# A change to a kernel

A Trainium2 kernel in raw Bass. Each change is traced through the code before it is run; then its result is given, and at the end why.

## The inputs

The reference program's inputs, by name, type and shape:

~~~text
x: float32 [2, 64, 64, 128]
L0_conv_w_qkv: float32 [128, 384]
L0_conv_b_qkv: float32 [384]
L0_conv_rpb: float32 [4, 13, 13]
L0_conv_w_proj: float32 [128, 128]
L0_conv_b_proj: float32 [128]
L1_attn_W: float32 [384, 128]
L1_attn_b: float32 [384]
L1_ffn_W: float32 [128, 128]
L1_ffn_V: float32 [128, 128]
L1_ffn_gamma: float32 [128]
L1_ffn_beta: float32 [128]
~~~

## The kernel

This version passes the check below. Parts that the changes do not touch are left out, as marked.

~~~python
import concourse.bass as bass
from concourse import mybir
from contextlib import ExitStack
def neighborhood_attention_linear_attention_rnn_kernel(
    nc: bass.Bass,
    x: bass.AP,
    w_qkv: bass.AP,
    b_qkv: bass.AP,
    rpb: bass.AP,
    w_proj: bass.AP,
    b_proj: bass.AP,
    attn_w: bass.AP,
# ... lines 13 to 22 left out
):
# ... lines 24 to 27 left out
    AX = mybir.AxisListType
    ds = bass.ds
    B, H, W, C = 2, 64, 64, 128
    NH, K = 4, 7
    HD = C // NH
    SCALE = HD ** -0.5
    PAD = K // 2
    HP, WP = H + 2 * PAD, W + 2 * PAD
    T = H * W
    NT = B * T // 128
# ... lines 38 to 51 left out
    GN_EPS, LN_EPS, BN_EPS, DEN_EPS = 1e-5, 1e-5, 1e-5, 1e-6
    G = 512
    NG = B * T // G
    GB = T // G
    GR = G // W
    TG = G // 128
    CH = 128
    L = T // CH
    WARM = 12
    COLS = B * CH
    CG = G // L
    AGREE = 2.0 ** -21
# ... lines 64 to 67 left out
    def tile(a, t):
        return a[:, bass.ds(t, 1), :].rearrange("p t c -> p (t c)")
    def wait(e, s, value):
        if not isinstance(value, int) or value > 0:
            e.wait_ge(s, value)
    with ExitStack() as whole:
        def tensors(stack):
            return lambda name, shape, dt=f32: stack.enter_context(nc.sbuf_tensor(name, shape, dt))
        def banks(stack):
            return lambda name, shape: stack.enter_context(nc.psum_tensor(name, shape, f32))
        def sem(name):
# ... lines 79 to 84 stand in the diff
        ident = sb("ident", [128, 128])
        ln_stats = sb("ln_stats", [128, NT, 6])
        ln_diff = sb("ln_diff", [128, NT])
        ln_var = sb("ln_var", [128, NT])
        ln_std = sb("ln_std", [128, NT])
        ln_mean = sb("ln_mean", [128, NT])
        ln_rstd = sb("ln_rstd", [128, NT])
        weights1 = sb("weights1", [128, 5, C])
        weights1_t = sb("weights1_t", [128, 5, C])
        attn_wt, ffn_wt, v_t = weights1_t[:, 0:3, :], weights1_t[:, 3, :], weights1_t[:, 4, :]
        attn_bqk = sb("attn_bqk", [128, 2])
        attn_bv = sb("attn_bv", [128, C])
        tri = sb("tri", [128, 128])
        gamma_c = sb("gamma_c", [128, 1])
        beta_c = sb("beta_c", [128, 1])
        weights1_in = sem("weights1_in")
        weights1_turned = sem("weights1_turned")
# ... lines 102 to 107 stand in the diff
        LN_STEPS = 9
        def layernorm_vector(dve, norm, part):
            step, before, t = ln_step[norm], part * LN_STEPS, (EARLY, LATE)[part]
            me, mo = ln_stats[:, t, 1], ln_stats[:, t, 4]
            se, so = ln_stats[:, t, 2], ln_stats[:, t, 5]
            diff, mean, var, std, rstd = ln_diff[:, t], ln_mean[:, t], ln_var[:, t], ln_std[:, t], ln_rstd[:, t]
            nc.vector.tensor_tensor(diff, me, mo, ALU.subtract).then_inc(step, 1)
            nc.vector.tensor_tensor(mean, me, mo, ALU.add).then_inc(step, 1)
            nc.vector.tensor_tensor(var, se, so, ALU.add).then_inc(step, 1)
            dve.wait_ge(step, before + 3)
            nc.vector.tensor_tensor(diff, diff, diff, ALU.mult).then_inc(step, 1)
            nc.vector.tensor_scalar(var, var, 1.0 / C, LN_EPS, ALU.mult, ALU.add).then_inc(step, 1)
            nc.vector.tensor_scalar(mean, mean, 0.5, None, ALU.mult).then_inc(step, 1)
            dve.wait_ge(step, before + 6)
            nc.vector.scalar_tensor_tensor(out=var, in0=diff, scalar=0.25, in1=var,
                                           op0=ALU.mult, op1=ALU.add).then_inc(step, 1)
            dve.wait_ge(ln_root[norm], part + 1)
            nc.vector.reciprocal(rstd, std).then_inc(step, 1)
            dve.wait_ge(step, before + 8)
            nc.vector.scalar_tensor_tensor(out=ln_diff[:, t], in0=mean, scalar=-1.0, in1=rstd,
                                           op0=ALU.mult, op1=ALU.mult).then_inc(step, 1)
        def layernorm_scalar(act, norm, part):
            t = (EARLY, LATE)[part]
            act.wait_ge(ln_step[norm], part * LN_STEPS + 7)
            nc.scalar.activation(ln_std[:, t], ln_var[:, t], ACT.Sqrt).then_inc(ln_root[norm], 1)
        with ExitStack() as layer0:
# ... lines 134 to 160 left out
            with ExitStack() as stage:
                sb = tensors(stage)
                pb = banks(stage)
# ... lines 164 to 218 left out
                with nc.Block() as block:
                    @block.sync
                    def _(sp):
# ... lines 222 to 249 left out
                    def _(act):
                        act.sem_inc(xt_ready, 2)
                        nc.scalar.preload_act_table(ACT.Identity)
                        with act.Fori(0, NG // 2) as r:
                            for s in range(2):
                                act.wait_ge(transposed, r * 2 + (s + 1))
                                nc.scalar.activation(x_t[:, ds(r * (2 * G) + s * G, G)], ps_t[s][:],
                                                     ACT.Identity).then_inc(xt_ready, 1)
                        nc.scalar.preload_act_table(ACT.Sqrt)
                        act.wait_ge(gn_step, 5)
                        nc.scalar.activation(gstd[:], gsq[:], ACT.Sqrt).then_inc(gn_root, 1)
                        nc.scalar.preload_act_table(ACT.Identity)
                    @block.tensor
                    def _(pe):
# ... lines 264 to 277 left out
                    def _(dve):
# ... lines 279 to 312 left out
                    def _(pool):
                        pool.dma_start(wqkv[:], w_qkv).then_inc(weights_in, 16)
                        pool.dma_start(gm[:], group_mean).then_inc(weights_in, 16)
                        pool.dma_start(bqk[:, 0:1], column(b_qkv[0:C])).then_inc(weights_in, 16)
                        pool.dma_start(bqk[:, 1:2], column(b_qkv[C:2 * C])).then_inc(weights_in, 16)
                        pool.dma_start(bv[:], row(b_qkv[2 * C:3 * C]).partition_broadcast(128)).then_inc(weights_in, 16)
                        nc.gpsimd.memset(zeros[:], 0.0).then_inc(zero_set, 1)
                        for b in range(B):
                            for edge in (slice(0, PAD), slice(HP - PAD, HP)):
                                nc.gpsimd.memset(k_map[:, b, edge, :], 0.0).then_inc(k_border_set, 1)
                            for edge in (slice(0, PAD), slice(WP - PAD, WP)):
                                nc.gpsimd.memset(k_map[:, b, PAD:PAD + H, edge], 0.0).then_inc(k_border_set, 1)
                with nc.Block() as block:
                    @block.gpsimd
                    def _(pool):
# ... lines 328 to 353 left out
                    def _(pe):
# ... lines 355 to 468 left out
            with ExitStack() as stage:
# ... lines 470 to 509 left out
                with nc.Block() as block:
                    @block.gpsimd
                    def _(pool):
                        pool.wait_ge(bp_in, 16)
                        for n in range(STRIPS):
                            for g in range(2):
                                pool.wait_ge(exponentiated, n * SC + (g + 1) * NH)
                                nc.gpsimd.tensor_copy(probs_rest[:, n % 2, g, :].rearrange("p (h k) -> p h k", h=NH),
                                                      probs[:, n % 2, g, :, FIRST:KEYS]).then_inc(gathered, 1)
                            pool.wait_ge(res_in, n // 2 * 16 + 16)
                            nc.gpsimd.tensor_tensor(res[:, n * ST:(n + 1) * ST, :], res[:, n * ST:(n + 1) * ST, :],
                                                    bp[:].unsqueeze(1).broadcast_to([128, ST, C]), ALU.add)\
                                .then_inc(bias_added, 1)
# ... lines 523 to 691 left out
                    def _(act):
                        def exponential(n, g, heads):
                            for h in heads:
                                act.wait_ge(biased, n * SC + g * NH + h + 1)
                                nc.scalar.activation(probs[:, n % 2, g, h, :], probs[:, n % 2, g, h, :], ACT.Exp,
                                                     bias=negmax[:, n % 2, g, h:h + 1], scale=-1.0)\
# ... lines 698 to 726 left out
        with ExitStack() as stage:
            sb = tensors(stage)
            pb = banks(stage)
            z = sb("z", [128, 2, TG, C])
            z_t = sb("z_t", [128, 2, G])
# ... lines 732 to 740 left out
            ps_z = pb("ps_z", [128, TG, 128])
# ... lines 742 to 744 left out
            ps_w = pb("ps_w", [128, TG, 128])
# ... lines 746 to 749 left out
            z_ready = sem("z_ready")
            z_turned = sem("z_turned")
            z_out = sem("z_out")
# ... lines 753 to 769 left out
            res_ready = sem("res_ready")
# ... lines 771 to 792 left out
            with nc.Block() as block:
                @block.gpsimd
                def _(pool):
# ... lines 796 to 807 left out
                    def step(g, s):
                        if not is_last(g):
                            combine(g + 1, 1 - s)
                    steps(pool, lambda: None, step)
                @block.tensor
                def _(pe):
# ... lines 814 to 830 left out
                    def ahead():
# ... lines 832 to 834 left out
                    def step(g, s):
# ... lines 836 to 861 left out
                        for i in range(TG):
                            if i == TG - 1 and not is_first(g):
                                pe.wait_ge(res_ready, g * TG - (TG - 2))
# ... lines 865 to 867 left out
                    def outputs(g, s):
                        pe.wait_ge(w_masked, g + 2)
                        pe.wait_ge(kv_step, g * (TG + 1) + (TG + 1))
                        pe.wait_ge(res_ready, g * TG + 1)
# ... lines 872 to 879 left out
                def _(act):
                    act.sem_inc(qk_read, 2)
                    act.sem_inc(k_out2, 1)
                    def normalise(g, s):
                        for i in range(TG):
                            t = g * TG + i
                            last = nc.scalar.activation(z[:, s, i, :], tile(res, t), ACT.Identity,
                                                        bias=z_shift[:, ds(t, 1)], scale=ln_rstd[:, ds(t, 1)])
                        last.then_inc(z_ready, 1)
                    def copy_z(g, s):
                        act.wait_ge(z_turned, g + 1)
                        nc.scalar.activation(z_t[:, s, :], ps_z[:].rearrange("p t c -> p (t c)"), ACT.Copy)\
                            .then_inc(z_out, 1)
# ... lines 893 to 899 left out
                    def ahead():
                        copy_z(0, 0)
                        layernorm_scalar(act, 0, 1)
                        nc.scalar.preload_act_table(ACT.Exp)
                        normalise(1, 1)
                        exponentials(0, 0)
                        act.wait_ge(ln_step[0], 2 * LN_STEPS)
                    def step(g, s):
                        if not is_last(g):
                            copy_z(g + 1, 1 - s)
                        act.wait_ge(k_turned, g + 1)
                        nc.scalar.activation(k_tok[:, s], ps_z[:], ACT.Copy).then_inc(k_out2, 1)
                        if not is_last(g):
                            exponentials(g + 1, 1 - s)
                        if not is_last(g, 2):
                            normalise(g + 2, s)
# ... lines 916 to 921 stand in the diff
                        last = nc.vector.tensor_scalar(z[:, 0, i, :], res[:, i, :], ln_mean[:, i:i + 1],
                                                       ln_rstd[:, i:i + 1], ALU.subtract, ALU.mult)
                    last.then_inc(z_ready, 1)
                    layernorm_vector(dve, 0, 1)
                    dve.wait_ge(one_set, 1)
                    dve.sem_inc(w_masked, 1)
                    dve.sem_inc(res_ready, 1)
                    dve.sem_inc(k_ready, 2)
                    nc.vector.memset(kv[:, 1, TG, :], 0.0).then_inc(kv_zeroed, 1)
                    dve.wait_ge(kv_zeroed, 1)
                    def combine(g, s):
                        dve.wait_ge(qk_read, g * 2 + 4)
                        nc.vector.scalar_tensor_tensor(out=qk_t[:, s, 1, :], in0=expo[:, s, 1, :], scalar=1.0,
                                                       in1=relu[:, s, 1, :], op0=ALU.min, op1=ALU.add)\
# ... lines 936 to 941 left out
                    def outputs(g):
                        dve.wait_ge(n_made, g + 2)
                        nc.vector.tensor_scalar(den[:, 0:3], ps_n[:, 0:3 * KVC]
                                                .rearrange("p (t c) -> p t c", c=KVC)[:, :, C],
                                                DEN_EPS, None, ALU.add).then_inc(den_ready, 1)
# ... lines 947 to 949 left out
                        nc.vector.reciprocal(den[:], den[:]).then_inc(den_ready, 1)
                        dve.wait_ge(den_ready, g * 3 + 3)
                        for i in reversed(range(TG)):
                            t = g * TG + i
                            nc.vector.scalar_tensor_tensor(out=tile(res, t), in0=n_bank(i)[:, 0:C],
                                                           scalar=den[:, i:i + 1], in1=tile(res, t),
                                                           op0=ALU.mult, op1=ALU.add).then_inc(res_ready, 1)
                    def statistics(g):
                        dve.wait_ge(res_ready, g * TG + (TG + 1))
                        for i in range(TG):
                            t = g * TG + i
                            nc.vector.bn_stats(tile(ln_stats, t), tile(res, t)).then_inc(stats_ready, 1)
                    def step(g, s):
# ... lines 963 to 984 left out
                    def ahead():
                        dve.wait_ge(qk_read, 3)
                        nc.vector.scalar_tensor_tensor(out=qk_t[:, 0, 0, :], in0=expo[:, 0, 0, :], scalar=1.0,
                                                       in1=relu[:, 0, 0, :], op0=ALU.min, op1=ALU.add)\
                            .then_inc(q_ready, 1)
                        combine(0, 0)
                        values(0, 0)
                    steps(dve, ahead, step, new_batch)
                    dve.wait_ge(z_ready, NG)
                    dve.wait_ge(stats_ready, EARLY.stop)
                    layernorm_vector(dve, 1, 0)
                    outputs(NG - 1)
# ... lines 997 to 1007 stand in the diff
            bstd = sb("bstd", [128, 1])
# ... lines 1009 to 1024 stand in the diff
            wx_read = sem("wx_read")
            bn_step = sem("bn_step")
# ... lines 1027 to 1309 stand in the diff
    import numpy as np
    size, k, qr, qc = 64, 7, 4, 8
    kr, kc = qr + k - 1, qc + k - 1
    def inside(first, n, keys):
        at = first + np.arange(n)
        start = np.clip(at - k // 2, 0, size - k)
        key = first - k // 2 + np.arange(keys)
        return (key[None] >= start[:, None]) & (key[None] < start[:, None] + k)
    rows = [inside(f, qr, kr) for f in (0, qr, size - qr)]
    cols = [inside(f, qc, kc) for f in (0, qc, size - qc)]
# ... lines 1320 to 1349 left out
~~~

## The check

Each version is built for the chip and then run in the instruction-level simulator with its race detector on. The run must end, and the outputs must be finite and agree with the reference within bounds. A version can fail by a data race, a semaphore race, a deadlock, NaN or inf, wrong values, a read of memory that it has not written, or a refusal by the build. The simulator fills memory that was never written with NaN and refuses most reads of bytes that still belong to an earlier tile. The race detector takes semaphore waits and drains, with what follows from them, as order. Queue order serves between TensorE's matmuls and transposes, except in the row-tile case below; on another engine it does not order a compute instruction's write after an earlier compute instruction's read, whatever the distance. It also counts as data races, when nothing orders them, two engines on one PSUM bank and 32-partition quadrant, reads included; two matmuls from different row tiles of one tiling mode into one bank and quadrant; and two Pool instructions in which different Q7 cores both read or both write the same 16 partitions, the cores being counted from each operand's start partition. A wait on an engine's compute instruction covers its earlier compute instructions. Most reads of SBUF or PSUM bytes last written under another tensor's name are refused, padding included.

## Change 1, to the kernel above

~~~diff
--- before.py
+++ after.py
@@ -79,6 +79,7 @@
             return whole.enter_context(nc.semaphore(name))
         v_map = nc.dram_tensor("v_map", (B, H, WP, VC), f32, kind="Internal").ap()
         v_windows = nc.dram_tensor("v_windows", (B, NB, HP, KC * VC), f32, kind="Internal").ap()
+        t_map = nc.dram_tensor("t_map", (B * T, C), f32, kind="Internal").ap()
         rpb_pad = nc.dram_tensor("rpb_pad", (NH, 2 * K - 1, KC + QC - 1), f32, kind="Internal").ap()
         sb = tensors(whole)
         res = sb("res", [128, NT, C])
@@ -102,6 +103,11 @@
         weights1_ready = sem("weights1_ready")
         x_tok = x.rearrange("b h w c -> (b h w) c").rearrange("(t p) c -> p t c", p=128)
         out_tok = out.rearrange("b h w c -> (b h w) c").rearrange("(t p) c -> p t c", p=128)
+        t_tok = t_map.rearrange("(t p) c -> p t c", p=128)
+        t_chunks = t_map.rearrange("(b p s) c -> p b s c", p=CH, s=L)
+        out_chunks = out.rearrange("b h w c -> (b h w) c").rearrange("(b p s) c -> p b s c", p=CH, s=L)
+        t_stored = sem("t_stored")
+        chunked_in = sem("chunked_in")
         EARLY, LATE = slice(0, NT - TG), slice(NT - TG, NT)
         ln_step = [sem(f"ln_step{i}") for i in range(2)]
         ln_root = [sem(f"ln_root{i}") for i in range(2)]
@@ -916,6 +922,14 @@
                     steps(act, ahead, step)
                     nc.scalar.preload_act_table(ACT.Sqrt)
                     layernorm_scalar(act, 1, 0)
+                @block.sync
+                def _(sp):
+                    for g in range(NG):
+                        sp.wait_ge(res_ready, g * TG + (TG + 1))
+                        sp.dma_start(t_tok[:, g * TG:(g + 1) * TG, :], res[:, g * TG:(g + 1) * TG, :])\
+                            .then_inc(t_stored, 16)
+                        if g == GB:
+                            sp.wait_ge(t_stored, GB * 16)
                 @block.vector
                 def _(dve):
                     for i in range(TG):
@@ -997,11 +1011,14 @@
                     statistics(NG - 1)
         with ExitStack() as stage:
             sb = tensors(stage)
+            pb = banks(stage)
             w_scaled = sb("w_scaled", [128, C])
             wn_t = sb("wn_t", [128, C])
             z = sb("z4", [128, 2, TG, C])
             z_t = sb("z4_t", [128, L, COLS])
+            chunked = sb("chunked", [128, B, L, C])
             states = sb("states", [128, L, COLS])
+            y_out = res[:].rearrange("p (b s) c -> p b s c", s=L)
             bstats = sb("bstats", [128, NG, 6])
             bmv = sb("bmv", [128, 2])
             bvar = sb("bvar", [128, 1])
@@ -1009,16 +1026,20 @@
             bscale = sb("bscale", [128, 1])
             bshift = sb("bshift", [128, 1])
             warm = sb("warm", [128, B, 2, CH])
-            start = sb("start", [128, B, CH])
+            begun = sb("begun", [128, B, CH + 1])
             latest = sb("latest", [128, B, 2, CH])
             gap = sb("gap", [128, B, CH])
             worst = sb("worst", [128, 1])
             worst_all = sb("worst_all", [1, 1])
             apart = sb("apart", [1, 1], i32)
             one_state = sb("one_state", [128, B])
-            z_ready = sem("z4_ready")
+            one_out = sb("one_out", [128, C])
+            ps_r = [[pb(f"ps_r{b}{i}", [128, CH]) for i in range(2)] for b in range(B)]
+            ps_a = [pb(f"ps_a{i}", [128, TG, 128]) for i in range(2)]
+            ps_x = [pb(f"ps4_x{i}", [128, G]) for i in range(2)]
+            ps_w, ps_1 = ps_x[0][:, 0:C], ps_x[1]
             z_ready_v = sem("z4_ready_v")
-            HALVES = TG // 2
+            z_ready_p = sem("z4_ready_p")
             z_turned = sem("z4_turned")
             z_out = sem("z4_out")
             wx_made = sem("wx_made")
@@ -1027,283 +1048,237 @@
             bn_root = sem("bn_root")
             wn_turned = sem("wn_turned")
             wn_ready = sem("wn_ready")
-            with ExitStack() as stage4:
-                pb = banks(stage4)
-                ps_z = [pb(f"ps4_z{i}", [128, TG, 128]) for i in range(2)]
-                ps_x = [pb(f"ps4_x{i}", [128, G]) for i in range(2)]
-                ps_w = pb("ps4_w", [128, C])
-                with nc.Block() as block:
-                    @block.tensor
-                    def _(pe):
-                        def turn(g, s):
-                            pe.wait_ge(z_ready, g + 1)
-                            pe.wait_ge(z_ready_v, g + 1)
-                            pe.wait_ge(z_out, g + 1)
-                            for i in range(TG):
-                                last = nc.tensor.transpose(ps_z[s][:, i, :], z[:, s, i, :], ident[:])
-                            last.then_inc(z_turned, 1)
-                        def product(g, s):
-                            pe.wait_ge(z_out, g + 3)
-                            pe.wait_ge(wx_read, g + 1)
-                            nc.tensor.matmul(ps_x[s][:], ffn_wt, z_t[:, :, ds(g * CG, CG)], start=True, stop=True)\
-                                .then_inc(wx_made, 1)
-                        turn(0, 0)
-                        with pe.Fori(0, NG // 2 - 1) as r:
-                            turn(r * 2 + 1, 1)
-                            product(r * 2, 0)
-                            turn(r * 2 + 2, 0)
-                            product(r * 2 + 1, 1)
-                        turn(NG - 1, 1)
-                        product(NG - 2, 0)
-                        product(NG - 1, 1)
-                        pe.wait_ge(bn_step, 4)
-                        nc.tensor.transpose(ps_w[:], w_scaled[:], ident[:]).then_inc(wn_turned, 1)
-                    @block.scalar
-                    def _(act):
-                        act.sem_inc(z_out, 2)
-                        def normalise(g, s):
-                            for i in range(HALVES):
-                                t = g * TG + i
-                                last = nc.scalar.activation(z[:, s, i, :], tile(res, t), ACT.Identity,
-                                                            bias=ln_diff[:, ds(t, 1)], scale=ln_rstd[:, ds(t, 1)])
-                            last.then_inc(z_ready, 1)
-                        normalise(0, 0)
-                        layernorm_scalar(act, 1, 1)
-                        normalise(1, 1)
-                        act.wait_ge(ln_step[1], 2 * LN_STEPS)
-                        def copy_z(g, s):
-                            act.wait_ge(z_turned, g + 1)
-                            nc.scalar.activation(z_t[:, :, ds(g * CG, CG)].rearrange("p s c -> p c s"),
-                                                 ps_z[s][:].rearrange("p t (c s) -> p (t c) s", s=L), ACT.Copy)\
-                                .then_inc(z_out, 1)
-                        with act.Fori(0, NG // 2 - 1) as r:
-                            for s in range(2):
-                                copy_z(r * 2 + s, s)
-                                normalise(r * 2 + (s + 2), s)
-                        copy_z(NG - 2, 0)
-                        copy_z(NG - 1, 1)
-                        nc.scalar.preload_act_table(ACT.Sqrt)
-                        act.wait_ge(bn_step, 2)
-                        nc.scalar.activation(bstd[:], bvar[:], ACT.Sqrt).then_inc(bn_root, 1)
-                        nc.scalar.preload_act_table(ACT.Sigmoid)
-                        act.wait_ge(wn_turned, 1)
-                        nc.scalar.activation(wn_t[:], ps_w[:], ACT.Copy).then_inc(wn_ready, 1)
-                    @block.vector
-                    def _(dve):
-                        dve.sem_inc(wx_read, 2)
-                        def normalise(g, s):
-                            for i in range(HALVES, TG):
-                                t = g * TG + i
-                                last = nc.vector.tensor_scalar(z[:, s, i, :], tile(res, t),
-                                                               ln_mean[:, ds(t, 1)], ln_rstd[:, ds(t, 1)],
-                                                               ALU.subtract, ALU.mult)
-                            last.then_inc(z_ready_v, 1)
-                        def statistics(g, s):
-                            dve.wait_ge(wx_made, g + 1)
-                            nc.vector.bn_stats(tile(bstats, g), ps_x[s][:]).then_inc(wx_read, 1)
-                        normalise(0, 0)
-                        normalise(1, 1)
-                        layernorm_vector(dve, 1, 1)
-                        dve.wait_ge(ln_step[1], 2 * LN_STEPS)
-                        with dve.Fori(0, NG // 2 - 1) as r:
-                            for s in range(2):
-                                dve.wait_ge(z_turned, r * 2 + (s + 1))
-                                normalise(r * 2 + (s + 2), s)
-                                statistics(r * 2 + s, s)
-                        statistics(NG - 2, 0)
-                        statistics(NG - 1, 1)
-                        dve.wait_ge(wx_read, NG + 2)
-                        nc.vector.bn_aggr(bmv[:], bstats[:].rearrange("p g s -> p (g s)")).then_inc(bn_step, 1)
-                        dve.wait_ge(bn_step, 1)
-                        nc.vector.tensor_scalar(bvar[:], bmv[:, 1:2], BN_EPS, None, ALU.add).then_inc(bn_step, 1)
-                        dve.wait_ge(bn_root, 1)
-                        nc.vector.reciprocal(bscale[:], bstd[:]).then_inc(bn_step, 1)
-                        dve.wait_ge(bn_step, 3)
-                        nc.vector.tensor_scalar(w_scaled[:], weights1[:, 3, :], bscale[:], gamma_c[:],
-                                                ALU.mult, ALU.mult)\
-                            .then_inc(bn_step, 1)
-                        nc.vector.scalar_tensor_tensor(out=bshift[:], in0=bmv[:, 0:1], scalar=bscale[:],
-                                                       in1=gamma_c[:], op0=ALU.mult, op1=ALU.mult).then_inc(bn_step, 1)
-                        dve.wait_ge(bn_step, 5)
-                        nc.vector.tensor_tensor(bshift[:], beta_c[:], bshift[:], ALU.subtract).then_inc(bn_step, 1)
-            middling = sem("middling")
+            constants_set = sem("constants_set")
+            warm_made = [sem(f"warm_made{b}") for b in range(B)]
             warmed = [sem(f"warmed{b}") for b in range(B)]
-            warm_made = [sem(f"warm_made{b}") for b in range(B)]
-            started = sem("started")
             step_made = [sem(f"step_made{b}") for b in range(B)]
             step_done = [sem(f"step_done{b}") for b in range(B)]
-            kept = [sem(f"kept{b}") for b in range(B)]
+            y_turned = sem("y_turned")
+            y_added = sem("y_added")
+            y_stored = sem("y_stored")
             seam_step = sem("seam_step")
             gap_turned = sem("gap_turned")
             apart_set = sem("apart_set")
             single_made = sem("single_made")
             single_done = sem("single_done")
             single_start = sem("single_start")
-            with ExitStack() as stage5:
-                pb = banks(stage5)
-                ps_r = [[pb(f"ps_r{b}{i}", [128, 512]) for i in range(2)] for b in range(B)]
-                ps_1 = pb("ps_one", [128, 512])
-                UW, U, UA = 6, 10, 16
-                assert WARM % UW == 0 and (L - 2) % U == 0 and L % UA == 0
-                def half(a, t, b):
-                    return tile(a, t)[:, b * CH:(b + 1) * CH]
-                with nc.Block() as block:
-                    @block.tensor
-                    def _(pe):
-                        def step(b, s, x_cols, y, ahead, made):
-                            nc.tensor.matmul(ps_r[b][s][:, 0:CH], wn_t[:], x_cols, start=True, stop=False)
-                            pe.wait_ge(*ahead)
-                            nc.tensor.matmul(ps_r[b][s][:, 0:CH], v_t, y, start=False, stop=True).then_inc(made, 1)
-                        pe.wait_ge(middling, 1)
-                        with pe.Fori(0, WARM // UW) as r:
-                            for u in range(UW):
-                                for b in range(B):
-                                    step(b, u % 2, half(z_t, r * UW + (u + L - WARM), b), warm[:, b, u % 2, :],
-                                         (warmed[b], r * UW + (u + 1)), warm_made[b])
+            UW, U = 6, 10
+            assert WARM % UW == 0 and UW % 2 == 0 and (L - 2) % U == 0 and U % 2 == 0
+            V_TILES = 2
+            ENDS = [s for s in range(L) if s % 4 == 3 and s < L - 4] + [L - 3, L - 2, L - 1]
+            def half(a, t, b):
+                return tile(a, t)[:, b * CH:(b + 1) * CH]
+            def normalise(e, i, tiles, ready):
+                e.wait_ge(ln_step[1], LN_STEPS * (2 if i == NG - 1 else 1))
+                if i >= 2:
+                    e.wait_ge(z_turned, i - 1)
+                for k in tiles:
+                    t = i * TG + k
+                    last = e.tensor_scalar(z[:, i % 2, k, :], res[:, t, :], ln_mean[:, t:t + 1],
+                                           ln_rstd[:, t:t + 1], ALU.subtract, ALU.mult)
+                last.then_inc(ready, 1)
+            with nc.Block() as block:
+                @block.sync
+                def _(sp):
+                    sp.dma_start(chunked[:, 0], t_chunks[:, 0]).then_inc(chunked_in, 16)
+                    sp.wait_ge(t_stored, NG * 16)
+                    sp.wait_ge(chunked_in, 16)
+                    sp.dma_start(chunked[:, 1], t_chunks[:, 1]).then_inc(chunked_in, 16)
+                    first = 0
+                    for s in ENDS:
+                        sp.wait_ge(y_added, 2 + s + 1)
+                        sp.dma_start(out_chunks[:, :, first:s + 1, :], y_out[:, :, first:s + 1, :])\
+                            .then_inc(y_stored, 16)
+                        first = s + 1
+                @block.gpsimd
+                def _(pool):
+                    nc.gpsimd.memset(warm[:, :, 0, :], 0.5).then_inc(constants_set, 1)
+                    nc.gpsimd.memset(begun[:], 0.0).then_inc(constants_set, 1)
+                    for i in range(NG):
+                        normalise(nc.gpsimd, i, range(V_TILES, TG), z_ready_p)
+                @block.tensor
+                def _(pe):
+                    def turn(g, s):
+                        pe.wait_ge(z_ready_v, g + 1)
+                        pe.wait_ge(z_ready_p, g + 1)
+                        pe.wait_ge(z_out, g + 1)
+                        for i in range(TG):
+                            last = nc.tensor.transpose(ps_a[s][:, i, :], z[:, s, i, :], ident[:])
+                        last.then_inc(z_turned, 1)
+                    def product(g, s):
+                        pe.wait_ge(z_out, g + 3)
+                        pe.wait_ge(wx_read, g + 1)
+                        nc.tensor.matmul(ps_x[s][:], ffn_wt, z_t[:, :, ds(g * CG, CG)], start=True, stop=True)\
+                            .then_inc(wx_made, 1)
+                    turn(0, 0)
+                    with pe.Fori(0, NG // 2 - 1) as r:
+                        turn(r * 2 + 1, 1)
+                        product(r * 2, 0)
+                        turn(r * 2 + 2, 0)
+                        product(r * 2 + 1, 1)
+                    turn(NG - 1, 1)
+                    product(NG - 2, 0)
+                    product(NG - 1, 1)
+                    pe.wait_ge(bn_step, 4)
+                    nc.tensor.transpose(ps_w, w_scaled[:], ident[:]).then_inc(wn_turned, 1)
+                    def step(b, s, x_cols, y, ahead, made):
+                        nc.tensor.matmul(ps_r[b][s][:], wn_t[:], x_cols, start=True, stop=False)
+                        pe.wait_ge(*ahead)
+                        nc.tensor.matmul(ps_r[b][s][:], v_t, y, start=False, stop=True).then_inc(made, 1)
+                    def turn_state(b, s):
+                        nc.tensor.transpose(ps_a[s][:, b, :], latest[:, b, s, :], ident[:]).then_inc(y_turned, 1)
+                    pe.wait_ge(wn_ready, 1)
+                    pe.wait_ge(constants_set, 2)
+                    with pe.Fori(0, WARM // UW) as r:
+                        for u in range(UW):
+                            for b in range(B):
+                                step(b, u % 2, half(z_t, r * UW + (u + L - WARM), b), warm[:, b, u % 2, :],
+                                     (warmed[b], r * UW + (u + 1)), warm_made[b])
+                    for b in range(B):
+                        step(b, 0, half(z_t, 0, b), begun[:, b, 0:CH], (warmed[b], WARM + 1), step_made[b])
+                    for b in range(B):
+                        step(b, 1, half(z_t, 1, b), latest[:, b, 0, :], (step_done[b], 1), step_made[b])
+                        turn_state(b, 0)
+                    with pe.Fori(0, (L - 2) // U) as r:
+                        for u in range(U):
+                            for b in range(B):
+                                step(b, u % 2, half(z_t, r * U + (u + 2), b), latest[:, b, 1 - u % 2, :],
+                                     (step_done[b], r * U + (u + 2)), step_made[b])
+                                if b == 0:
+                                    pe.wait_ge(y_added, r * U + (u + 2))
+                                turn_state(b, 1 - u % 2)
+                    pe.wait_ge(y_added, L)
+                    for b in range(B):
+                        pe.wait_ge(step_done[b], L)
+                        turn_state(b, (L - 1) % 2)
+                    pe.wait_ge(seam_step, 2)
+                    nc.tensor.transpose(ps_1[0:1, 0:128], worst[:], ident[:]).then_inc(gap_turned, 1)
+                @block.scalar
+                def _(act):
+                    act.sem_inc(z_out, 2)
+                    layernorm_scalar(act, 1, 1)
+                    with act.Fori(0, NG // 2) as r:
+                        for s in range(2):
+                            act.wait_ge(z_turned, r * 2 + (s + 1))
+                            nc.scalar.activation(z_t[:, :, ds(r * (2 * CG) + s * CG, CG)].rearrange("p s c -> p c s"),
+                                                 ps_a[s][:].rearrange("p t (c s) -> p (t c) s", s=L), ACT.Copy)\
+                                .then_inc(z_out, 1)
+                    nc.scalar.preload_act_table(ACT.Sqrt)
+                    act.wait_ge(bn_step, 2)
+                    nc.scalar.activation(bstd[:], bvar[:], ACT.Sqrt).then_inc(bn_root, 1)
+                    nc.scalar.preload_act_table(ACT.Sigmoid)
+                    act.wait_ge(wn_turned, 1)
+                    nc.scalar.activation(wn_t[:], ps_w, ACT.Copy).then_inc(wn_ready, 1)
+                    act.wait_ge(bn_step, 6)
+                    act.wait_ge(constants_set, 2)
+                    for b in range(B):
+                        act.sem_inc(warmed[b], 1)
+                    for k in range(WARM):
                         for b in range(B):
-                            pe.wait_ge(warmed[b], WARM + 1)
-                            step(b, 0, z_t[:, 0, b * CH:(b + 1) * CH], start[:, b, :], (started, 1), step_made[b])
+                            act.wait_ge(warm_made[b], k + 1)
+                            to = warm[:, b, 1 - k % 2, :] if k < WARM - 1 else begun[:, b, 1:CH + 1]
+                            nc.scalar.activation(to, ps_r[b][k % 2][:], ACT.Sigmoid, bias=bshift[:])\
+                                .then_inc(warmed[b], 1)
+                    for s in range(L):
                         for b in range(B):
-                            step(b, 1, z_t[:, 1, b * CH:(b + 1) * CH], latest[:, b, 0, :],
-                                 (step_done[b], 1), step_made[b])
-                        with pe.Fori(0, (L - 2) // U) as r:
-                            for u in range(U):
-                                for b in range(B):
-                                    step(b, u % 2, half(z_t, r * U + (u + 2), b), latest[:, b, 1 - u % 2, :],
-                                         (step_done[b], r * U + (u + 2)), step_made[b])
-                        pe.wait_ge(seam_step, 3)
-                        nc.tensor.transpose(ps_1[0:1, 0:128], worst[:], ident[:]).then_inc(gap_turned, 1)
-                    @block.scalar
-                    def _(act):
+                            act.wait_ge(step_made[b], s + 1)
+                            nc.scalar.activation(latest[:, b, s % 2, :], ps_r[b][s % 2][:], ACT.Sigmoid,
+                                                 bias=bshift[:]).then_inc(step_done[b], 1)
+                @block.vector
+                def _(dve):
+                    dve.sem_inc(wx_read, 2)
+                    def statistics(g, s):
+                        dve.wait_ge(wx_made, g + 1)
+                        nc.vector.bn_stats(tile(bstats, g), ps_x[s][:]).then_inc(wx_read, 1)
+                    normalise(nc.vector, 0, range(V_TILES), z_ready_v)
+                    normalise(nc.vector, 1, range(V_TILES), z_ready_v)
+                    layernorm_vector(dve, 1, 1)
+                    for g in range(NG):
+                        if g + 2 < NG:
+                            normalise(nc.vector, g + 2, range(V_TILES), z_ready_v)
+                        statistics(g, g % 2)
+                    dve.wait_ge(wx_read, NG + 2)
+                    nc.vector.bn_aggr(bmv[:], bstats[:].rearrange("p g s -> p (g s)")).then_inc(bn_step, 1)
+                    dve.wait_ge(bn_step, 1)
+                    nc.vector.tensor_scalar(bvar[:], bmv[:, 1:2], BN_EPS, None, ALU.add).then_inc(bn_step, 1)
+                    dve.wait_ge(bn_root, 1)
+                    nc.vector.reciprocal(bscale[:], bstd[:]).then_inc(bn_step, 1)
+                    dve.wait_ge(bn_step, 3)
+                    nc.vector.tensor_scalar(w_scaled[:], weights1[:, 3, :], bscale[:], gamma_c[:],
+                                            ALU.mult, ALU.mult)\
+                        .then_inc(bn_step, 1)
+                    nc.vector.scalar_tensor_tensor(out=bshift[:], in0=bmv[:, 0:1], scalar=bscale[:],
+                                                   in1=gamma_c[:], op0=ALU.mult, op1=ALU.mult).then_inc(bn_step, 1)
+                    dve.wait_ge(bn_step, 5)
+                    nc.vector.tensor_tensor(bshift[:], beta_c[:], bshift[:], ALU.subtract).then_inc(bn_step, 1)
+                    dve.sem_inc(y_added, 2)
+                    dve.wait_ge(chunked_in, 16 * B)
+                    for s in range(L):
+                        dve.wait_ge(y_turned, B * (s + 1))
+                        nc.vector.tensor_tensor(y_out[:, :, s, :], ps_a[s % 2][:, 0:B, :], chunked[:, :, s, :], ALU.add)\
+                            .then_inc(y_added, 1)
+                    for b in range(B):
+                        dve.wait_ge(step_done[b], L)
+                    nc.vector.tensor_tensor(gap[:], latest[:, :, (L - 1) % 2, :], begun[:, :, 1:CH + 1], ALU.subtract)\
+                        .then_inc(seam_step, 1)
+                    dve.wait_ge(seam_step, 1)
+                    nc.vector.tensor_reduce(worst[:], gap[:].rearrange("p b c -> p (b c)"), AX.X, ALU.max,
+                                            apply_absolute_value=True).then_inc(seam_step, 1)
+                    dve.wait_ge(gap_turned, 1)
+                    nc.vector.tensor_reduce(worst_all[:], ps_1[0:1, 0:128], AX.X, ALU.max).then_inc(seam_step, 1)
+                    dve.wait_ge(seam_step, 3)
+                    nc.vector.tensor_scalar(apart[:], worst_all[:], AGREE, None, ALU.is_gt).then_inc(apart_set, 1)
+            with nc.Block() as block:
+                @block.sync
+                def _(sp):
+                    sp.wait_ge(y_stored, 16 * len(ENDS))
+                @block.tensor
+                def _(pe):
+                    flag = pe.alloc_register("pe_apart")
+                    pe.reg_load(flag, apart[0:1, 0:1])
+                    with pe.If_ne(flag, 0):
+                        pe.wait_ge(single_start, 1)
+                        with pe.Fori(0, CH) as c:
+                            with pe.Fori(0, L) as i:
+                                cols = z_t[:, ds(i, 1), :].rearrange("p s (b c) -> p (s b) c", b=B)[:, :, ds(c, 1)]\
+                                    .rearrange("p b c -> p (b c)")
+                                pe.wait_ge(single_done, c * L + i + 1)
+                                nc.tensor.matmul(ps_1[:, 0:B], wn_t[:], cols, start=True, stop=False)
+                                nc.tensor.matmul(ps_1[:, 0:B], v_t, one_state[:], start=False, stop=True)\
+                                    .then_inc(single_made, 1)
                         for b in range(B):
-                            act.sem_inc(warmed[b], 1)
-                        with act.Fori(0, WARM // UW) as r:
-                            for u in range(UW):
-                                for b in range(B):
-                                    act.wait_ge(warm_made[b], r * UW + (u + 1))
-                                    nc.scalar.activation(warm[:, b, 1 - u % 2, :], ps_r[b][u % 2][:, 0:CH], ACT.Sigmoid,
-                                                         bias=bshift[:]).then_inc(warmed[b], 1)
-                        with act.Fori(0, L // UA) as r:
-                            for u in range(UA):
-                                for b in range(B):
-                                    act.wait_ge(kept[b], r * UA + (u + 1))
-                                    act.wait_ge(step_made[b], r * UA + (u + 1))
-                                    nc.scalar.activation(latest[:, b, u % 2, :], ps_r[b][u % 2][:, 0:CH],
-                                                         ACT.Sigmoid, bias=bshift[:]).then_inc(step_done[b], 1)
-                    @block.vector
-                    def _(dve):
-                        nc.vector.memset(warm[:, :, 0, :], 0.5).then_inc(middling, 1)
-                        nc.vector.memset(start[:], 0.0).then_inc(seam_step, 1)
+                            for s in range(L):
+                                pe.wait_ge(single_done, T + 1 + b * L + s)
+                                nc.tensor.matmul(ps_1[:, 0:128], states[:, s, b * CH:(b + 1) * CH], ident[:],
+                                                 start=True, stop=False)
+                                nc.tensor.matmul(ps_1[:, 0:128], ident[:], chunked[:, b, s, :], start=False, stop=True)\
+                                    .then_inc(single_made, 1)
+                @block.scalar
+                def _(act):
+                    flag = act.alloc_register("act_apart")
+                    act.reg_load(flag, apart[0:1, 0:1])
+                    with act.If_ne(flag, 0):
+                        act.wait_ge(single_start, 1)
+                        act.sem_inc(single_done, 1)
+                        with act.Fori(0, CH) as c:
+                            with act.Fori(0, L) as i:
+                                act.wait_ge(single_made, c * L + i + 1)
+                                cols = states[:, ds(i, 1), :].rearrange("p s (b c) -> p (s b) c", b=B)\
+                                    [:, :, ds(c, 1)].rearrange("p b c -> p (b c)")
+                                nc.scalar.activation(cols, ps_1[:, 0:B], ACT.Sigmoid, bias=bshift[:])
+                                nc.scalar.activation(one_state[:], ps_1[:, 0:B], ACT.Sigmoid, bias=bshift[:])\
+                                    .then_inc(single_done, 1)
                         for b in range(B):
-                            dve.wait_ge(warmed[b], WARM + 1)
-                        dve.wait_ge(seam_step, 1)
-                        nc.vector.tensor_copy(start[:, :, 1:CH], warm[:, :, 0, 0:CH - 1]).then_inc(started, 1)
-                        for b in range(B):
-                            dve.sem_inc(kept[b], 2)
-                        with dve.Fori(0, L // UA) as r:
-                            for u in range(UA):
-                                for b in range(B):
-                                    dve.wait_ge(step_done[b], r * UA + (u + 1))
-                                    nc.vector.tensor_copy(half(states, r * UA + u, b), latest[:, b, u % 2, :])\
-                                        .then_inc(kept[b], 1)
-                        for b in range(B):
-                            dve.wait_ge(kept[b], L + 2)
-                        nc.vector.tensor_tensor(gap[:], states[:, L - 1, :].rearrange("p (b c) -> p b c", b=B),
-                                                warm[:, :, 0, :], ALU.subtract).then_inc(seam_step, 1)
-                        dve.wait_ge(seam_step, 2)
-                        nc.vector.tensor_reduce(worst[:], gap[:].rearrange("p b c -> p (b c)"), AX.X, ALU.max,
-                                                apply_absolute_value=True).then_inc(seam_step, 1)
-                        dve.wait_ge(gap_turned, 1)
-                        nc.vector.tensor_reduce(worst_all[:], ps_1[0:1, 0:128], AX.X, ALU.max).then_inc(seam_step, 1)
-                        dve.wait_ge(seam_step, 4)
-                        nc.vector.tensor_scalar(apart[:], worst_all[:], AGREE, None, ALU.is_gt).then_inc(apart_set, 1)
-                with nc.Block() as block:
-                    @block.tensor
-                    def _(pe):
-                        flag = pe.alloc_register("pe_apart")
-                        pe.reg_load(flag, apart[0:1, 0:1])
-                        with pe.If_ne(flag, 0):
-                            pe.wait_ge(single_start, 1)
-                            with pe.Fori(0, CH) as c:
-                                with pe.Fori(0, L) as i:
-                                    cols = z_t[:, ds(i, 1), :].rearrange("p s (b c) -> p (s b) c", b=B)[:, :, ds(c, 1)]\
-                                        .rearrange("p b c -> p (b c)")
-                                    pe.wait_ge(single_done, c * L + i + 1)
-                                    nc.tensor.matmul(ps_1[:, 0:B], wn_t[:], cols, start=True, stop=False)
-                                    nc.tensor.matmul(ps_1[:, 0:B], v_t, one_state[:], start=False, stop=True)\
-                                        .then_inc(single_made, 1)
-                    @block.scalar
-                    def _(act):
-                        flag = act.alloc_register("act_apart")
-                        act.reg_load(flag, apart[0:1, 0:1])
-                        with act.If_ne(flag, 0):
-                            act.wait_ge(single_start, 1)
-                            act.sem_inc(single_done, 1)
-                            with act.Fori(0, CH) as c:
-                                with act.Fori(0, L) as i:
-                                    act.wait_ge(single_made, c * L + i + 1)
-                                    cols = states[:, ds(i, 1), :].rearrange("p s (b c) -> p (s b) c", b=B)\
-                                        [:, :, ds(c, 1)].rearrange("p b c -> p (b c)")
-                                    nc.scalar.activation(cols, ps_1[:, 0:B], ACT.Sigmoid, bias=bshift[:])
-                                    nc.scalar.activation(one_state[:], ps_1[:, 0:B], ACT.Sigmoid, bias=bshift[:])\
-                                        .then_inc(single_done, 1)
-                    @block.vector
-                    def _(dve):
-                        nc.vector.memset(one_state[:], 0.0).then_inc(single_start, 1)
-            with ExitStack() as stage6:
-                pb = banks(stage6)
-                sb = tensors(stage6)
-                YS = 4
-                y_t = sb("y_t", [128, YS, CG, L])
-                OS = 8
-                y_out = sb("y_out", [128, OS, TG, C])
-                ps_y = [pb(f"ps6_y{i}", [128, TG, 128]) for i in range(YS)]
-                y_ready = sem("y_ready")
-                y_turned = sem("y_turned")
-                y_added = sem("y_added")
-                y_stored = [sem(f"y_stored{i}") for i in range(OS)]
-                with nc.Block() as block:
-                    @block.scalar
-                    def _(act):
-                        act.sem_inc(y_turned, YS)
-                        with act.Fori(0, NG // YS) as r:
-                            for s in range(YS):
-                                act.wait_ge(y_turned, r * YS + (s + 1))
-                                nc.scalar.activation(
-                                    y_t[:, s], states[:, :, ds(r * (YS * CG) + s * CG, CG)]
-                                    .rearrange("p s c -> p c s"), ACT.Copy).then_inc(y_ready, 1)
-                    @block.tensor
-                    def _(pe):
-                        with pe.Fori(0, NG // YS) as r:
-                            for s in range(YS):
-                                pe.wait_ge(y_ready, r * YS + (s + 1))
-                                pe.wait_ge(y_added, r * YS + (s + 1))
-                                flat = y_t[:, s].rearrange("p c s -> p (c s)")
-                                for i in range(TG):
-                                    last = nc.tensor.transpose(ps_y[s][:, i, :], flat[:, i * 128:(i + 1) * 128],
-                                                               ident[:])
-                                last.then_inc(y_turned, 1)
-                    @block.vector
-                    def _(dve):
-                        dve.sem_inc(y_added, YS)
-                        with dve.Fori(0, NG // OS) as r:
-                            for s in range(OS):
-                                dve.wait_ge(y_turned, r * OS + (s + YS + 1))
-                                dve.wait_ge(y_stored[s], r * 16 + 16)
-                                nc.vector.tensor_tensor(y_out[:, s], ps_y[s % YS][:],
-                                                        res[:, ds(r * (OS * TG) + s * TG, TG), :], ALU.add)\
-                                    .then_inc(y_added, 1)
-                    @block.sync
-                    def _(sp):
-                        for s in range(OS):
-                            sp.sem_inc(y_stored[s], 16)
-                        with sp.Fori(0, NG // OS) as r:
-                            for s in range(OS):
-                                sp.wait_ge(y_added, r * OS + (s + YS + 1))
-                                sp.dma_start(out_tok[:, ds(r * (OS * TG) + s * TG, TG), :], y_out[:, s])\
-                                    .then_inc(y_stored[s], 16)
-                        for s in range(OS):
-                            sp.wait_ge(y_stored[s], 16 * (NG // OS + 1))
+                            for s in range(L):
+                                act.wait_ge(single_made, T + 1 + b * L + s)
+                                act.wait_ge(y_stored, 16 * (len(ENDS) + b * L + s))
+                                nc.scalar.activation(one_out[:], ps_1[:, 0:128], ACT.Copy).then_inc(single_done, 1)
+                                act.wait_ge(single_done, T + 2 + b * L + s)
+                                nc.scalar.dma_start(out_chunks[:, b, s, :], one_out[:]).then_inc(y_stored, 16)
+                        act.wait_ge(y_stored, 16 * (len(ENDS) + B * L))
+                @block.vector
+                def _(dve):
+                    nc.vector.memset(one_state[:], 0.0).then_inc(single_start, 1)
 _INS = ["x", "L0_conv_w_qkv", "L0_conv_b_qkv", "L0_conv_rpb", "L0_conv_w_proj", "L0_conv_b_proj",
         "L1_attn_W", "L1_attn_b", "L1_ffn_W", "L1_ffn_V", "L1_ffn_gamma", "L1_ffn_beta"]
 def _window_mask():
~~~

### Trace

1. The hunks, in order.
 - DRAM `t_map` (8192 x 128).
 - Views `t_tok`, `t_chunks`, `out_chunks`; semaphores `t_stored`, `chunked_in`.
 - A new sync body in the attention block stores `res` to `t_map` in 16 DMAs.
 - The tail stage now holds its PSUM banks itself. It adds `chunked`, makes `y_out` a view of `res`, and turns `start` into `begun` [128, B, 129]. It adds `one_out`, `ps_r`, `ps_a` and `ps_x`, with `ps_w` and `ps_1` as slices of `ps_x`.
 - Three stages merge into one block plus a fallback block. Normalise is split between VectorE and Pool; `states` is written only in the fallback.

2. Constants. NG = 8192/512 = 16, GB = 8, TG = 4, L = 32, CG = 16, NT = 64 = B*L. The `y_out` view (b s) therefore fits `res`. A row p, b, s of `out_chunks` is token b*4096 + p*32 + s, and `t_chunks` uses the same order.

3. The new stores. For each g, SP waits `res_ready >= g*TG + 5`. With the initial increment of 1 and four per group, that means group g's outputs are all in `res`. The source is complete, and nothing printed in that block writes those tiles again.

4. The pacing of the stores. Trip g = 0 issues store 0 with +16 on `t_stored`; trips 1 to 7 do the same, for 128 promised. Trip g = 8 first issues store 8, and only then reaches `if g == GB: sp.wait_ge(t_stored, GB * 16)`, a wait for 128. Can 128 be reached without store 0 having landed? Nine stores of 16 make 144 possible, and no earlier wait on `t_stored` retires any of them. Stores 1 to 8 alone give 8 * 16 = 128. Mixtures of partial counts give it too.

5. Does the SP queue close that? The Trainium skill's DMA page says completion is not FIFO per issuing engine. It also says that two DMAs in flight on one semaphore let a wait pass before the earlier one has landed. The `res_ready` wait before store 8 orders it after VectorE's work, not after any earlier store. In practice the earlier stores have had a group's time each, but no wait records it. So the wait for 128 can be met by different sets of increments.

6. What rests on that wait? In the tail block SP starts with `sp.dma_start(chunked[:, 0], t_chunks[:, 0])`, with no `t_stored` wait in front; `sp.wait_ge(t_stored, NG * 16)` comes after it. Batch 0 covers stores 0 to 7, so the wait for 128 is its only printed cover. Block ends order the engines; nothing printed shows them retiring DMAs. Batch 1 is covered by the total of 256, which only all sixteen stores can reach.

7. Normalise. `normalise` waits `ln_step[1] >= 9`, met by part 0 at the end of the attention block, and 18 for i = 15. For i = 2 it waits `z_turned >= 1`, so turn 0 has read slot 0; for i = 15 it waits 14, so turn 13 has read slot 1. VectorE takes tiles 0 and 1, Pool tiles 2 and 3. Every Pool operand starts at partition 0, so each core stays on its own partitions. Pool touches SBUF only.

8. Could the turn and product loops lock? `turn(2)` needs `z_out >= 3` (2 initial plus copy 0) and both ready counts at 3. VectorE makes group 2 at g = 0, before `statistics(0)`. `product(13)` needs `wx_read >= 14`, which is statistics 0 to 11. VectorE's normalise of group 15 waits for turn 13, issued before `product(13)`. No cycle.

9. PSUM. `ps_r` names four tensors, `ps_a` two and `ps_x` two. `ps_a` and `ps_x` fill 2 KiB each; `ps_r` is 512 B each. The Trainium skill does not say how the raw allocator places short tensors. One bank each makes exactly eight, which the reuse of `ps_x` for `ps_w` and `ps_1` fits. No finding is taken from this. `ps_w` is written after `bn_step >= 4`, past the last `bn_stats`. `ps_1` is written after `seam_step >= 2`, with `ps_x[1]` already read.

10. Warm-up. PE waits for `constants_set` 2 before reading `warm`. Step k's first matmul overwrites `ps_r[b][k%2]`; step k-1 waited `warmed >= k`, which covers activation k-2, the previous reader. The last trip, k = 11, writes `begun[:, b, 1:129]`. Step 0 reads `begun[:, b, 0:128]` after `warmed >= 13`, and column 0 is Pool's zero.

11. Main chain. At u = 0, r = 0 (step 2) PE waits `step_done >= 2`, then `y_added >= 2`, and turns state 1 into `ps_a[1]`. A middle trip, step 12, turns state 11 after `y_added >= 12`, so state 9's add from that bank is done. The final `y_added >= 32` covers state 29 before state 31. ACT at step s overwrites the slot of state s-2 after `step_made >= s+1`, a matmul later in PE order than that state's transpose. VectorE waits `y_turned >= 2(s+1)`, so both batches are in the bank it reads.

12. Reuse of `res`. VectorE waits `chunked_in >= 32` before writing `y_out`. The second chunk load is issued only after all 256 of `t_stored`, so the stores have finished reading `res`. Pool's reads of `res` precede the turns. The output DMAs wait `y_added >= s + 3` for the last row they carry.

13. The seam. `gap` reads `latest[:, :, 1, :]` after `step_done >= 32` and `begun` after the chain. The `seam_step` counts 1, 2, 3 match their waits. `y_stored` is awaited only at its total of 16 * len(ENDS) before the branch; the fallback issues its stores one at a time.

14. SBUF: `res`, `z_t`, `chunked` and `states` are 32 KiB each, and the rest is small against 208 KiB.

15. Weighing. Step 4 stands: nine stores share `t_stored` when 128 is awaited, so the increments that meet the wait are not fixed. The unordered read of `t_map` in step 6 is its consequence and comes later, in the next block. Deadlock, space and PSUM reuse found no fault. The forecast is a semaphore race at `sp.wait_ge(t_stored, GB * 16)`. The remaining doubt is whether the detector treats stores from one queue as completing in order.

Verdict before the run: it fails with a semaphore race (chance of passing: 22 in 100).

### Result

The version failed with a semaphore race.

~~~text
SemaphoreRace: SP (I-7075) waits for semaphore $103 t_stored >= 128, which can be met by SP (I-7057) (incremented it to 16), SP (I-7059) (incremented it to 32), SP (I-7061) (incremented it to 48), SP (I-7063) (incremented it to 64), SP (I-7065) (incremented it to 80), SP (I-7067) (incremented it to 96), SP (I-7069) (incremented it to 112), SP (I-7071) (incremented it to 128) and also by SP (I-7059) (incremented it to 32), SP (I-7061) (incremented it to 48), SP (I-7063) (incremented it to 64), SP (I-7065) (incremented it to 80), SP (I-7067) (incremented it to 96), SP (I-7069) (incremented it to 112), SP (I-7071) (incremented it to 128), SP (I-7073) (incremented it to 144): on hardware the wait may pass after either.
~~~

## Trying a fix

Step 4 found it: stores 0 to 7 (I-7057 to I-7071) or stores 1 to 8 (I-7059 to I-7073) can satisfy `t_stored` >= 128. The repair here is to place store 8 after that wait; `chunked[:, 0]` still needs it.

~~~diff
--- before.py
+++ after.py
@@ -926,9 +926,9 @@
                 def _(sp):
                     for g in range(NG):
+                        if g == GB:
+                            sp.wait_ge(t_stored, GB * 16)
                         sp.wait_ge(res_ready, g * TG + (TG + 1))
                         sp.dma_start(t_tok[:, g * TG:(g + 1) * TG, :], res[:, g * TG:(g + 1) * TG, :])\
                             .then_inc(t_stored, 16)
-                        if g == GB:
-                            sp.wait_ge(t_stored, GB * 16)
                 @block.vector
                 def _(dve):
~~~

Before store 8, only eight increments of 16 exist, so 128 needs stores 0 to 7 in full, and stores 8 to 15 follow the wait. The total of 256 still needs all sixteen. No printed engine holds up these stores, so no deadlock appears. `chunked_in` and `y_stored` are awaited at full totals. The doubt is a hidden fault in the merged tail, chiefly whether the short `ps_r` tensors share a PSUM bank. Chance of passing: 80 in 100.

The patched version passed the check.

The pass confirms that the reordered wait removes the race and that the merged tail hides no second fault the check sees; the patched version was not run on a chip. It cures the fault, but store 8 now waits for the first eight to land; a semaphore per batch would free it. The forecast's "`chunked_in` and `y_stored` are awaited at full totals" holds only for the totals issued so far: SP also awaits `chunked_in` at 16 before it issues the second load, and ACT awaits intermediate `y_stored` counts, each equal to all that has been issued by then. Its "No printed engine holds up these stores" is false too: they wait for VectorE's `res_ready`.

## Why change 1 failed

The rule is on the Trainium skill's DMA page: completion is not FIFO per issuing engine, and a wait can pass before an earlier DMA sharing its semaphore has landed. Before the change there was no `t_map`, so these lines had no such wait.

On a chip the skill page allows the early pass, after which `chunked` could take stale `t_map` bytes. With whole groups between stores this looks rare; not run.

The trace in hindsight. The forecast was right, by the true cause. Step 4 decided it and holds, as do steps 5 and 6.

Step 13 is false in "`y_stored` is awaited only at its total of 16 * len(ENDS) before the branch". No `y_stored` wait stands before it: SP's is in its own body of the second block, and ACT's are inside `If_ne`, at `16 * (len(ENDS) + b * L + s)` and at the end at `16 * (len(ENDS) + B * L)`.

Step 9 left bank placement open; the pass of the patched version settles it for the build.

Step 15's doubt about the detector is settled for this wait: it does not take the stores' increments of `t_stored` as landing in order, though one queue issues them. In the patched version step 6's load still has no wait directly before it, but it now rests on a wait that only the stores it reads can meet.

To carry over. When a change makes several DMAs count on one semaphore, check at each wait which DMAs beyond the awaited count may already be in flight on it: if one of them is ordered neither after the wait nor after the completions that the wait counts, the wait can be met without an earlier DMA. Wait at the full total before issuing more, or give each group that is awaited separately its own semaphore.
